# A change to a kernel

A Trainium2 kernel in raw Bass. Each change is traced through the code before it is run; then its result is given, and at the end why.

## The inputs

From the reference program:

~~~python
kernel_name = 'mk_seq_postln_d1_jaxref_r8_e00cc0'
~~~

The reference program's inputs, by name, type and shape:

~~~text
L0_attn_hidden_states: float32 [16, 256, 128]
L0_attn_in_w_cls: float32 [384, 128]
L0_attn_in_b_cls: float32 [384]
L0_attn_out_w_cls: float32 [128, 128]
L0_attn_out_b_cls: float32 [128]
L0_attn_in_w_loc: float32 [384, 128]
L0_attn_in_b_loc: float32 [384]
L0_attn_out_w_loc: float32 [128, 128]
L0_attn_out_b_loc: float32 [128]
L0_ffn_gate_w: float32 [64, 128]
L0_ffn_gate_bias: float32 [64]
L0_ffn_We_gate: float32 [64, 128, 64]
L0_ffn_We_up: float32 [64, 128, 64]
L0_ffn_We_down: float32 [64, 64, 128]
L0_ffn_Ws_gate: float32 [128, 64]
L0_ffn_Ws_up: float32 [128, 64]
L0_ffn_Ws_down: float32 [64, 128]
~~~

## The kernel

This version passes the check below. Parts that the changes do not touch are left out, as marked.

~~~python
import numpy as np
import concourse.bass as bass
from concourse import mybir
from contextlib import ExitStack
P = 128
BATCH, SEQ, E = 16, 256, 128
HEADS, DH, WIN = 16, 8, 16
NG, GH = 4, 4
TOK = BATCH * SEQ
NT = SEQ // P
QT = P - 2 * WIN
QN = [QT, QT, SEQ - 2 * QT]
NW = len(QN)
XW = QT * (NW - 1) + P
EXP, F, TOPK, NGRP, TOPG = 64, 64, 8, 8, 4
GS = EXP // NGRP
NPAIR = EXP // 2 + 1
QUARTERS = 4
QTOK = TOK // QUARTERS
SUB = 512
NSUB = QTOK // SUB
NEG = -1e30
EPS = 1e-5
ROUTE_SCALE = 2.5
SM_SCALE = 1.0 / float(np.sqrt(DH))
C_ID = 0
C_MQ = C_ID + P
C_MT = C_MQ + NW * P
C_SELM = C_MT + NW * QT
C_HEAD = C_SELM + NG * P
C_J = C_HEAD + HEADS
C_TOK = C_J + EXP + 2
C_C = C_TOK + NT * P
C_N = C_C + 3
B_QK, B_V, B_O, B_N = 0, 8 * P, 9 * P, 10 * P
W_QK = 0
W_V = W_QK + 8 * P
W_O, W_OC, W_QC, W_KC, W_VC = (W_V + P * n for n in range(1, 6))
W_G = W_VC + P
W_BQC, W_BKC, W_BVC = W_G + EXP, W_G + EXP + 1, W_G + EXP + 2
W_N = W_BVC + 1
def build(nc, x, wsmall, brows, gbias, wexp, consts, out):
    f32, f32r, bf16 = mybir.dt.float32, mybir.dt.float32r, mybir.dt.bfloat16
    ALU, ACT, AX = mybir.AluOpType, mybir.ActivationFunctionType, mybir.AxisListType
    ctx = ExitStack()
    with ctx:
        def sb(name, shape, dt=f32):
            return ctx.enter_context(nc.sbuf_tensor(name, shape, dt))
        def sem(name):
            return ctx.enter_context(nc.semaphore(name))
        def hold(eng):
            eng.sem_inc(holds, 1)
# ... lines 53 to 77 left out
        QB = sb("QB", [P, 2, NG, SEQ], f32r)
        KP = sb("KP", [P, 2, NG, XW], f32r)
        V = sb("V", [P, 2, NW, HEADS, 32])
# ... lines 81 to 126 left out
        wl = sb("wl", [P, 3, 3, P], f32r)
        wsel = sb("wsel", [P, 3, 2, F], f32r)
        SG, SU, H = (V[:].rearrange("p i w h c -> p (i w h c)")[:, NSUB * SUB * n:NSUB * SUB * (n + 1)]
                     .rearrange("p (s n) -> p s n", s=NSUB) for n in range(3))
        hh = sb("hh", [P, 3, NSUB, SUB], f32r)
        hl = sb("hl", [P, 3, NSUB, SUB], f32r)
        YT = sb("YT", [P, NSUB, SUB])
# ... lines 134 to 136 left out
        ymv = sb("ymv", [P, 4, 2])
        yve = sb("yve", [P, 4])
        yrs = sb("yrs", [P, 4])
        yo = sb("yo", [P, NSUB, 4, E])
        bank = [ctx.enter_context(nc.psum_tensor(f"bank{n}", [P, 512], f32)) for n in range(8)]
        bkF, bkB = bank[0], bank[1]
        S_bk, ST_bk = bank[2:4], bank[4:6]
        bkT, bkC = bank[6], bank[7]
        bkTb = bkT[:].bitcast(bf16)
        G_bk, U_bk, W_bk, Y_bk = bank[0:2], bank[2:4], bank[4:6], bank[6:8]
        ld_c, ld_x, ld_r, cst_ok, pool_c = sem("ld_c"), sem("ld_x"), sem("ld_r"), sem("cst_ok"), sem("pool_c")
        xfree = sem("xfree")
        xT_ps, xT_sb = sem("xT_ps"), sem("xT_sb")
        qk_ps, qk_hi, qk_sb = sem("qk_ps"), sem("qk_hi"), sem("qk_sb")
        v_ps, v_sb = sem("v_ps"), sem("v_sb")
        cu_s, cr_s = sem("cu_s"), sem("cr_s")
        s_ps, smax, m_ps, m_sb = sem("s_ps"), sem("smax"), sem("m_ps"), sem("m_sb")
        st_ps, expd, pv_ps, cn, cT_ps = sem("st_ps"), sem("expd"), sem("pv_ps"), sem("cn"), sem("cT_ps")
        b_ps = sem("b_ps")
# ... lines 156 to 158 left out
        o_ps, dveq, var_s, pw_s, x1_s = sem("o_ps"), sem("dveq"), sem("var_s"), sem("pw_s"), sem("x1_s")
        x1T_ps, x1T_sb, g_ps, th_s, wc_s, w_ps, wT_s = (sem(n) for n in (
            "x1T_ps", "x1T_sb", "g_ps", "th_s", "wc_s", "w_ps", "wT_s"))
        x1c_s, x1l_s = sem("x1c_s"), sem("x1l_s")
        holds = sem("holds")
        yq = sem("yq")
        ld_w, wh_s, wl_s, wsel_s = sem("ld_w"), sem("wh_s"), sem("wl_s"), sem("wsel_s")
        g_ps2, u_ps, w_b, sg_s, su_s, h_s, hh_s, hl_s, y_ps = (sem(n) for n in (
            "g_ps2", "u_ps", "w_b", "sg_s", "su_s", "h_s", "hh_s", "hl_s", "y_ps"))
        yT_s, yt_ps, yrr, yvar, ypw, yo_s, st_o = (sem(n) for n in (
            "yT_s", "yt_ps", "yrr", "yvar", "ypw", "yo_s", "st_o"))
        block = ctx.enter_context(nc.Block())
        NQ = 4
        NS = NW * GH
        TRIOS = NPAIR // 3
        ATQ, BKQ = 10, 17
        @block.sync
        def _(sp):
            sp.dma_start(cst[:], consts).then_inc(ld_c, 16)
            sp.dma_start(wts[:], wsmall).then_inc(ld_c, 16)
            sp.dma_start(brow[:], brows).then_inc(ld_c, 16)
            sp.dma_start(gb[:], gbias.partition_broadcast(P)).then_inc(ld_c, 16)
            xv = x.rearrange("(b t p) e -> b p t e", t=NT, p=P)
            def load_x(b, u):
                sp.dma_start(xin[:, u], xv[b]).then_inc(ld_x, 16)
            def load_residual(b):
                sp.wait_ge(xfree, b + 1)
                hold(sp)
                sp.dma_start(xres[:], xv[b]).then_inc(ld_r, 16)
            load_x(0, 0)
            sp.wait_ge(ld_x, 16)
            load_x(1, 1)
            load_residual(0)
            with sp.Fori(0, BATCH // 2 - 1) as i:
                for u in range(2):
                    sp.wait_ge(clsV, 14 * i + 7 * u + 6)
                    hold(sp)
                    load_x(2 * i + 2 + u, u)
                    load_residual(2 * i + 1 + u)
            load_residual(BATCH - 1)
            def load(j, n, pair):
                sp.wait_ge(wl_s, n)
                hold(sp)
                sp.wait_ge(ld_w, 16 * n)
                hold(sp)
                sp.dma_start(wraw[:, (j + 1) % 3], wexp[pair]).then_inc(ld_w, 16)
            ov = out.rearrange("(q t p) e -> q p t e", t=SUB // P, p=P)
            sp.dma_start(wraw[:, 0], wexp[0]).then_inc(ld_w, 16)
            def store(q, s):
                i = NSUB * q + s - NSUB
                sp.wait_ge(yo_s, i + 1)
                hold(sp)
                sp.wait_ge(st_o, 16 * i + 32)
                hold(sp)
                sp.dma_start(ov[i], yo[:, s]).then_inc(st_o, 16)
            def load_trio(q, k, stores):
                for j in range(3):
                    load(j, q * NPAIR + 3 * k + j + 1, 3 * k + j + 1)
                    if stores and j < NSUB:
                        store(q, j)
            with sp.Fori(0, TRIOS) as k:
                load_trio(0, k, False)
            with sp.Fori(1, QUARTERS) as q:
                load_trio(q, 0, False)
                load_trio(q, 1, True)
                with sp.Fori(2, TRIOS) as k:
                    load_trio(q, k, False)
            for s in range(NSUB):
                store(QUARTERS, s)
            sp.wait_ge(st_o, 16 * QUARTERS * NSUB + 32)
        @block.gpsimd
        def _(pool):
# ... lines 231 to 234 left out
            pool.memset(negmb[:], 0.0).then_inc(pool_c, 1)
            pool.memset(gtop[:], 3e38).then_inc(pool_c, 1)
            pool.memset(ctxT[:], 0.0).then_inc(pool_c, 1)
            pool.memset(cpad[:], 0.0).then_inc(pool_c, 1)
            pool.memset(neg_half[:], -0.5).then_inc(pool_c, 1)
            pool.sem_inc(x1c_s, 1)
            pool.wait_ge(pool_c, 9)
            pool.memset(V[:, :, :, :, DH:DH + 1], 1.0).then_inc(pool_c, 1)
            pool.wait_ge(pool_c, 10)
            with pool.Fori(0, BATCH) as b:
                pool.wait_ge(var_s, b + 1)
                pool.tensor_tensor(rstd[:], veps[:], neg_half[:, 0:NT], ALU.pow).then_inc(pw_s, 1)
                pool.wait_ge(x1_s, b + 1)
                pool.tensor_copy(x1_all[:, bass.ds(NT * b, NT), :], x1t[:]).then_inc(x1c_s, 1)
                pool.wait_ge(x1T_sb, 2 * b + 2)
                pool.tensor_tensor(x1Tl[:, bass.ds(SEQ * b, SEQ)], x1Tf[:],
                                   x1Th[:, bass.ds(SEQ * b, SEQ)].bitcast(f32),
                                   ALU.subtract).then_inc(x1l_s, 1)
                pool.wait_ge(wr_s, b + 1)
                pool.tensor_tensor(wn[:], wun[:], wrec[:].unsqueeze(2).broadcast_to((P, NT, EXP)),
                                   ALU.mult).then_inc(poolq, 1)
                pool.wait_ge(poolq, 3 * b + 1)
                hold(pool)
                pool.tensor_scalar(wn[:], wn[:], ROUTE_SCALE, None, ALU.mult).then_inc(poolq, 1)
                pool.wait_ge(poolq, 3 * b + 2)
                hold(pool)
                pool.tensor_copy(wcat[:, :, 0], wn[:]).then_inc(poolq, 1)
                pool.wait_ge(poolq, 3 * b + 3)
                pool.tensor_tensor(wcat[:, :, 1], wn[:], wcat[:, :, 0].bitcast(f32), ALU.subtract).then_inc(wc_s, 1)
            def low_part(j, n):
                pool.wait_ge(wh_s, n + 1)
                pool.tensor_tensor(wl[:, j], wraw[:, j], wh[:, j].bitcast(f32), ALU.subtract).then_inc(wl_s, 1)
            def low_hidden(j, s, n):
                pool.wait_ge(hh_s, NSUB * n + s + 1)
                pool.tensor_tensor(hl[:, j, s], H[:, s], hh[:, j, s].bitcast(f32),
                                   ALU.subtract).then_inc(hl_s, 1)
            pool.sem_inc(wl_s, 2)
            pool.sem_inc(hl_s, 2)
            low_part(0, 0)
            def trio(q, k, tail, start=False):
                for j in range(3):
                    n = q * NPAIR + 3 * k + j
                    if not (start and j == 0):
                        low_hidden((j + 2) % 3, 1, n - 1)
                    low_part((j + 1) % 3, n + 1)
                    low_hidden(j, 0, n)
                    if tail and j > 0:
                        inverse_out(q, j - 1)
            def inverse_out(q, s):
                pool.wait_ge(yvar, NSUB * q + s - NSUB + 1)
                pool.tensor_tensor(yrs[:], yve[:], neg_half[:], ALU.pow).then_inc(ypw, 1)
            trio(0, 0, False, True)
            with pool.Fori(1, TRIOS) as k:
                trio(0, k, False)
            with pool.Fori(1, QUARTERS) as q:
                trio(q, 0, True)
                with pool.Fori(1, TRIOS) as k:
                    trio(q, k, False)
            low_hidden(2, 1, QUARTERS * NPAIR - 1)
            for s in range(NSUB):
                inverse_out(QUARTERS, s)
        @block.scalar
        def _(act):
# ... lines 298 to 303 left out
            act.activation(brow_h[:], brow[:], ACT.Copy).then_inc(cst_ok, 1)
            act.preload_act_table(ACT.Exp)
            act.sem_inc(expd, 2)
            act.sem_inc(cu_s, 1)
            act.sem_inc(cr_s, 1)
            act.sem_inc(th_s, 1)
            act.sem_inc(wT_s, 1)
            act.sem_inc(v_sb, 1)
            def x_rows(b, u):
                act.wait_ge(xT_ps, b + 1)
                act.activation(xT[:, u, WIN:WIN + SEQ], bkF[:, 0:SEQ], ACT.Copy).then_inc(xT_sb, 1)
            def high(b, k):
                act.wait_ge(qk_ps, NQ * b + k + 1)
                act.activation(hi4[:], bkF[:], ACT.Copy).then_inc(qk_hi, 1)
            def values(b, u):
                act.wait_ge(v_ps, b + 1)
                act.activation(V[:, u, :, :, 0:DH],
                               bkF[:, 0:NW * P].rearrange("p (w h d) -> p w h d", w=NW, h=HEADS),
                               ACT.Copy).then_inc(v_sb, 1)
            def max_row(b, t):
                act.wait_ge(m_ps, NW * b + t + 1)
                act.activation(negmT[:, 0:QN[t]], bkTb[:, 0:QN[t]], ACT.Copy).then_inc(m_sb, 1)
            def exps(b, t, groups=range(GH)):
                for r in groups:
                    act.wait_ge(st_ps, NS * b + GH * t + r + 1)
                    act.activation(Pe[:, r, :, 0:QN[t]],
                                   ST_bk[r % 2][:, 0:NG * QN[t]].rearrange("p (g q) -> p g q", g=NG),
                                   ACT.Exp, scale=SM_SCALE).then_inc(expd, 1)
            def context(b, t):
                act.wait_ge(pv_ps, NW * b + t + 1)
                act.activation(cu[:, 0:NG * QN[t]], bkC[:, 0:NG * QN[t]], ACT.Copy).then_inc(cu_s, 1)
            def ctx_rows(b, t):
                act.wait_ge(cT_ps, NW * b + t + 1)
                lo = 1 if t == 0 else 0
                act.activation(ctxT[:, QT * t + lo:QT * t + QN[t]], bkT[:, lo:QN[t]],
                               ACT.Copy).then_inc(cr_s, 1)
            def x1_rows(b):
                act.wait_ge(x1T_ps, b + 1)
                act.activation(x1Tf[:], bkB[:, 0:SEQ], ACT.Copy).then_inc(x1T_sb, 1)
                act.activation(x1Th[:, bass.ds(SEQ * b, SEQ)], bkB[:, 0:SEQ], ACT.Copy).then_inc(x1T_sb, 1)
            def gate_tanh(b):
                act.wait_ge(g_ps, b + 1)
                act.activation(th[:].rearrange("p j e -> p (j e)"), bkB[:, 0:NT * EXP], ACT.Tanh,
                               scale=0.5).then_inc(th_s, 1)
            def route_rows(b):
                act.wait_ge(w_ps, b + 1)
                act.activation(wT_all[:, bass.ds(SEQ * b, SEQ)], bkB[:, 0:SEQ], ACT.Copy).then_inc(wT_s, 1)
            def batch(b, u, back, front):
                max_row(b, 0)
                if front:
                    x_rows(b + 1, 1 - u)
                exps(b, 0, range(0, 2))
                if front:
                    high(b + 1, 0)
                exps(b, 0, range(2, GH))
                max_row(b, 1)
                if back:
                    x1_rows(b - 1)
                    gate_tanh(b - 1)
                act.wait_ge(clsP, 6 * b + 1)
                act.activation(cq[:], bkB[:, 0:1], ACT.Identity, bias=wts[:, W_BQC:W_BQC + 1]).then_inc(clsA, 1)
                context(b, 0)
                exps(b, 1)
                act.wait_ge(clsV, 7 * b + 3)
                act.activation(ca[:], bkB[0:HEADS, 0:SEQ], ACT.Exp, bias=cmax[:, 1:2], scale=SM_SCALE,
                               accum_out=csum[:, 0:1]).then_inc(clsA, 1)
                if front:
                    high(b + 1, 1)
                context(b, 1)
                ctx_rows(b, 0)
                max_row(b, 2)
                if front:
                    high(b + 1, 2)
                exps(b, 2, range(0, 2))
                if front:
                    high(b + 1, 3)
                exps(b, 2, range(2, GH))
                ctx_rows(b, 1)
                if front:
                    values(b + 1, 1 - u)
                context(b, 2)
                ctx_rows(b, 2)
                if back:
                    route_rows(b - 1)
            x_rows(0, 0)
            for k in range(NQ):
                high(0, k)
            values(0, 0)
            batch(0, 0, False, True)
            with act.Fori(0, BATCH // 2 - 1) as i:
                batch(2 * i + 1, 1, True, True)
                batch(2 * i + 2, 0, True, True)
            batch(BATCH - 1, 1, True, False)
            x1_rows(BATCH - 1)
            gate_tanh(BATCH - 1)
            route_rows(BATCH - 1)
            act.preload_act_table(ACT.Silu)
            act.sem_inc(sg_s, 2)
            act.sem_inc(yT_s, 2)
            def high_part(j, n):
                act.wait_ge(ld_w, 16 * n + 16)
                act.wait_ge(y_ps, NSUB * n + 1)
                act.activation(wh[:, j], wraw[:, j], ACT.Copy).then_inc(wh_s, 1)
            def hidden(s, n):
                act.wait_ge(g_ps2, NSUB * n + s + 1)
                act.wait_ge(su_s, NSUB * n + s + 1)
                act.activation(SG[:, s], G_bk[s][:], ACT.Silu).then_inc(sg_s, 1)
            def high_hidden(j, s, n):
                act.wait_ge(h_s, NSUB * n + s + 3)
                act.activation(hh[:, j, s], H[:, s], ACT.Copy).then_inc(hh_s, 1)
            high_part(0, 0)
            def out_rows(q, s):
                act.wait_ge(y_ps, NSUB * q * NPAIR + s + 4)
                act.activation(YT[:, s], Y_bk[s][:], ACT.Copy).then_inc(yT_s, 1)
            def trio(q, k, tail, start=False):
                for j in range(3):
                    n = q * NPAIR + 3 * k + j
                    hidden(0, n)
                    if tail and j == 0:
                        out_rows(q, 0)
                    if not (start and j == 0):
                        high_hidden((j + 2) % 3, 1, n - 1)
                    high_part((j + 1) % 3, n + 1)
                    hidden(1, n)
                    if tail and j == 0:
                        out_rows(q, 1)
                    high_hidden(j, 0, n)
            trio(0, 0, False, True)
            with act.Fori(1, TRIOS) as k:
                trio(0, k, False)
            with act.Fori(1, QUARTERS) as q:
                trio(q, 0, True)
                with act.Fori(1, TRIOS) as k:
                    trio(q, k, False)
            high_hidden(2, 1, QUARTERS * NPAIR - 1)
            for s in range(NSUB):
                out_rows(QUARTERS, s)
        @block.vector
        def _(dve):
            links = {}
            def link(ins, base, chain):
                links[chain] += 1
                ins.then_inc(chain, 1)
                dve.wait_ge(chain, base + links[chain])
            dve.wait_ge(cst_ok, 6)
            dve.scalar_tensor_tensor(brow_r[:], brow_h[:].bitcast(f32), c_b[0:4], brow[:],
                                     ALU.mult, ALU.add).then_inc(cst_ok, 1)
            dve.wait_ge(pool_c, 10)
            dve.sem_inc(smax, 2)
            dve.sem_inc(cn, 1)
            dve.sem_inc(xfree, 1)
            def rows_of(b, k, u):
                dve.wait_ge(qk_hi, NQ * b + k + 1)
                g = 2 * (k % 2)
                dst, c = (QB[:, u, g:g + 2, :], c_q) if k < 2 else (KP[:, u, g:g + 2, WIN:WIN + SEQ], c_k)
                dve.scalar_tensor_tensor(dst, hi4[:].bitcast(f32).rearrange("p (a s) -> p a s", a=2), c,
                                         bkF[:].rearrange("p (a s) -> p a s", a=2),
                                         ALU.mult, ALU.add).then_inc(qk_sb, 1)
            def maxima(b, t, groups=range(GH)):
                n = QN[t]
# ... lines 464 to 473 left out
            def normalise(b, t):
                n = QN[t]
                cv = bkT[0:n, :].rearrange("p (g r c) -> p g r c", g=NG, r=GH)
                dve.wait_ge(b_ps, NW * b + t + 1)
                link(dve.reciprocal(rec[0:n], cv[:, :, :, DH]), ATQ * b, dveq)
                dve.tensor_tensor(ctxn[0:n], cv[:, :, :, 0:DH],
                                  rec[0:n].unsqueeze(3).broadcast_to((n, NG, GH, DH)), ALU.mult).then_inc(cn, 1)
            def residual(b):
                base = BKQ * b
                dve.wait_ge(o_ps, b + 1)
                dve.wait_ge(ld_r, 16 * b + 16)
                dve.tensor_tensor(rr[:].rearrange("p j e -> p (j e)"), bkB[:, 0:NT * E],
                                  xres[:].rearrange("p j e -> p (j e)"), ALU.add).then_inc(xfree, 1)
                dve.wait_ge(xfree, b + 2)
                for j in range(NT):
                    last = dve.bn_stats(st6[:, j], rr[:, j])
                link(last, base, backq)
                hold(dve)
                for j in range(NT):
                    last = dve.bn_aggr(mv[:, j], st6[:, j])
                link(last, base, backq)
                dve.tensor_scalar(veps[:], mv[:, :, 1], EPS, None, ALU.add).then_inc(var_s, 1)
            def norm1(b):
                dve.wait_ge(pw_s, b + 1)
                dve.wait_ge(x1c_s, b + 1)
                for j in range(NT):
                    last = dve.tensor_scalar(x1t[:, j], rr[:, j], mv[:, j, 0:1], rstd[:, j:j + 1],
                                             ALU.subtract, ALU.mult)
                last.then_inc(x1_s, 1)
            def group_sums(b):
                base = BKQ * b
                dve.wait_ge(th_s, b + 2)
# ... lines 506 to 512 left out
                link(dve.tensor_tensor(gs[:], g8[:, :, :, 0], g8[:, :, :, 1], ALU.add), base, backq)
            def keep_groups(b):
                base = BKQ * b
                hold(dve)
# ... lines 517 to 525 left out
                link(dve.scalar_tensor_tensor(msk[:].rearrange("p j (a s) -> p j a s", a=NGRP),
                                              gout[:].unsqueeze(3).broadcast_to((P, NT, NGRP, GS)), NEG,
                                              sc[:].rearrange("p j (a s) -> p j a s", a=NGRP),
                                              ALU.mult, ALU.add), base, backq)
            def top_experts(b):
                base = BKQ * b
                hold(dve)
# ... lines 533 to 540 left out
                link(dve.tensor_tensor(wun[:], sg[:], sel[:], ALU.mult), base, backq)
            def inverse_sums(b):
                base = BKQ * b
                link(dve.reduce_sum(wsum[:], wun[:], AX.X), base, backq)
                link(dve.tensor_scalar(wsum[:], wsum[:], 1e-20, None, ALU.add), base, backq)
                dve.reciprocal(wrec[:], wsum[:]).then_inc(wr_s, 1)
            def cls_max(b):
                dve.wait_ge(clsP, 6 * b + 3)
                link(dve.tensor_reduce(cmax[:, 0:1], bkB[0:HEADS, 0:SEQ], AX.X, ALU.max, negate=True), ATQ * b, dveq)
                dve.tensor_scalar(cmax[:, 1:2], cmax[:, 0:1], SM_SCALE, None, ALU.mult).then_inc(clsV, 1)
            def cls_probs(b):
                dve.wait_ge(clsA, 2 * b + 2)
                link(dve.reciprocal(csum[:, 1:2], csum[:, 0:1]), ATQ * b, dveq)
                dve.tensor_scalar(ca[:], ca[:], csum[:, 1:2], None, ALU.mult).then_inc(clsV, 1)
            def cls_ctx(b):
                dve.wait_ge(clsP, 6 * b + 6)
                link(dve.tensor_tensor(cmm[:], bkB[:, 0:HEADS], head_mask, ALU.mult), ATQ * b, dveq)
                link(dve.reduce_sum(cctx[:], cmm[:], AX.X), ATQ * b, dveq)
                dve.tensor_tensor(cpad[:, 0:1], cctx[:], wts[:, W_BVC:W_BVC + 1], ALU.add).then_inc(clsV, 1)
            def cls_copy(b, k, dst, cols):
                dve.wait_ge(clsP, 6 * b + k)
                dve.tensor_copy(dst, bkB[:, 0:cols]).then_inc(clsV, 1)
            def batch(b, u, back, front):
                links[dveq] = links[backq] = 0
                maxima(b, 0, range(2, GH))
                maxima(b, 1)
                if back:
                    residual(b - 1)
                    norm1(b - 1)
                if front:
                    rows_of(b + 1, 0, 1 - u)
                maxima(b, 2)
                dve.wait_ge(clsA, 2 * b + 1)
                dve.tensor_scalar(qblk[:], head_mask, cq[:, 0:1], None, ALU.mult).then_inc(clsV, 1)
                if back:
                    group_sums(b - 1)
                cls_copy(b, 2, cqt[:], HEADS)
                normalise(b, 0)
                cls_max(b)
                cls_probs(b)
                if front:
                    rows_of(b + 1, 1, 1 - u)
                if back:
                    keep_groups(b - 1)
                cls_copy(b, 4, cat[:].rearrange("p j h -> p (j h)"), NT * HEADS)
                if front:
                    rows_of(b + 1, 2, 1 - u)
                cls_copy(b, 5, cxb[:], HEADS)
                normalise(b, 1)
                if back:
                    top_experts(b - 1)
                if front:
                    rows_of(b + 1, 3, 1 - u)
                if back:
                    inverse_sums(b - 1)
                cls_ctx(b)
                if front:
                    maxima(b + 1, 0, range(0, 2))
                normalise(b, 2)
                assert links[dveq] == ATQ and links[backq] in (0, BKQ), links
            for k in range(NQ):
                rows_of(0, k, 0)
            maxima(0, 0, range(0, 2))
            batch(0, 0, False, True)
            with dve.Fori(0, BATCH // 2 - 1) as i:
                batch(2 * i + 1, 1, True, True)
                batch(2 * i + 2, 0, True, True)
            batch(BATCH - 1, 1, True, False)
            links[backq] = 0
            for part in (residual, norm1, group_sums, keep_groups, top_experts, inverse_sums):
                part(BATCH - 1)
            dve.wait_ge(x1c_s, BATCH + 1)
            dve.sem_inc(su_s, 2)
            dve.sem_inc(h_s, 2)
            dve.sem_inc(yrr, 2)
            dve.sem_inc(st_o, 32)
            def hidden(s, n, routed):
                c = NSUB * n + s
                dve.wait_ge(sg_s, c + 3)
                dve.wait_ge(u_ps, c + 1)
                dve.tensor_tensor(SU[:, s], SG[:, s], U_bk[s][:], ALU.mult).then_inc(su_s, 1)
                dve.wait_ge(su_s, c + 3)
                dve.wait_ge(hl_s, c + 1)
                if routed is None:
                    dve.tensor_copy(H[:, s], SU[:, s]).then_inc(h_s, 1)
                else:
                    dve.wait_ge(w_b, routed + s + 1)
                    dve.tensor_tensor(H[:, s], SU[:, s], W_bk[s][:], ALU.mult).then_inc(h_s, 1)
            YL = 2
            def select(j, pair):
                dve.tensor_copy(wsel[:, (j + 1) % 3], jsel[:, bass.ds(2 * pair, 2)].unsqueeze(2)
                                .broadcast_to((P, 2, F))).then_inc(wsel_s, 1)
            def add_x1(q, s):
                i = NSUB * q + s - NSUB
                dve.wait_ge(yt_ps, i + 1)
                dve.tensor_tensor(yr[:, s], W_bk[s][:].rearrange("p (t e) -> p t e", e=E),
                                  x1_all[:, bass.ds((SUB // P) * i, SUB // P), :], ALU.add).then_inc(yrr, 1)
            def statistics(q, s):
# ... lines 639 to 649 left out
            def finish(q, s):
                i = NSUB * q + s - NSUB
                dve.wait_ge(ypw, i + 1)
                dve.wait_ge(st_o, 16 * i + 16)
                for t in range(SUB // P):
                    last = dve.tensor_scalar(yo[:, s, t], yr[:, s, t], ymv[:, t, 0:1], yrs[:, t:t + 1],
                                             ALU.subtract, ALU.mult)
                last.then_inc(yo_s, 1)
                dve.wait_ge(yo_s, i + 1)
                hold(dve)
            def quarter(q, tail):
                for s in range(NSUB):
                    hidden(s, q * NPAIR, None)
                    if s == 0:
                        select(0, 0)
                if tail:
                    for s in range(NSUB):
                        add_x1(q, s)
                for j in (1, 2):
                    for s in range(NSUB):
                        hidden(s, q * NPAIR + j, q * NSUB * (NPAIR - 1) + NSUB * (j - 1))
                        if s == 0:
                            select(j, j)
                        if tail:
                            (statistics, finish)[s](q, j - 1)
                with dve.Fori(1, TRIOS) as k:
                    for j in range(3):
                        for s in range(NSUB):
                            hidden(s, q * NPAIR + 3 * k + j,
                                   q * NSUB * (NPAIR - 1) + NSUB * 3 * (k - 1) + NSUB * (j + 2))
                            if s == 0:
                                select(j, 3 * k + j)
            quarter(0, False)
            with dve.Fori(1, QUARTERS) as q:
                quarter(q, True)
            for s in range(NSUB):
                add_x1(QUARTERS, s)
            for s in range(NSUB):
                statistics(QUARTERS, s)
                finish(QUARTERS, s)
        @block.tensor
        def _(pe):
            def mm(o, a, b_, first, last):
                return pe.matmul(o, a, b_, start=first, stop=last)
            pe.wait_ge(cst_ok, 7)
            pe.wait_ge(pool_c, 10)
            def x_rows(b, u):
                pe.wait_ge(ld_x, 16 * b + 16)
                pe.wait_ge(v_sb, b + 1)
                for j in range(NT):
                    last = pe.transpose(bkF[:, P * j:P * (j + 1)], xin[:, u, j], ident)
                last.then_inc(xT_ps, 1)
            def project(b, u, k):
                if k == 0:
                    pe.wait_ge(xT_sb, b + 1)
                else:
                    pe.wait_ge(qk_sb, NQ * b + k)
                for m in range(2):
# ... lines 708 to 712 left out
            def values(b, u):
                pe.wait_ge(qk_sb, NQ * b + NQ)
                for t in range(NW):
                    o = bkF[:, P * t:P * (t + 1)]
                    mm(o, ones_r[:, 0:P], brow_r[0:2, B_V:B_V + P], True, False)
                    last = mm(o, xT[:, u, QT * t:QT * t + P], wts[:, W_V:W_V + P], False, True)
                last.then_inc(v_ps, 1)
# ... lines 720 to 732 left out
            def max_rows(b, t):
                n = QN[t]
                pe.wait_ge(mb_s, NW * b + t + 1)
                if t != 1:
                    pe.wait_ge(cr_s, NW * b + (1 if t == 0 else 2))
                hold(pe)
                pe.transpose(bkTb[:, 0:n], negmb[0:n].rearrange("p r c -> p (r c)"),
# ... lines 740 to 777 left out
            def ctx_t(b, t):
                n = QN[t]
                pe.wait_ge(cn, NW * b + t + 2)
                hold(pe)
                pe.transpose(bkT[:, 0:n], ctxn[0:n].rearrange("p g r d -> p (g r d)"),
                             ident[0:n, 0:n]).then_inc(cT_ps, 1)
            def out_proj(b):
                pe.wait_ge(cr_s, NW * (b + 1) + 1)
                pe.wait_ge(clsV, 7 * b + 7)
                pe.wait_ge(wT_s, b + 1)
                for j in range(NT):
                    o = bkB[:, P * j:P * (j + 1)]
                    mm(o, tok_r[:, j], brow_r[:, B_O:B_O + P], True, False)
                    if j == 0:
                        mm(o, cpad[:], wts[:, W_OC:W_OC + P], False, False)
                    last = mm(o, ctxT[:, P * j:P * (j + 1)], wts[:, W_O:W_O + P], False, True)
                last.then_inc(o_ps, 1)
            def x1_rows(b):
                pe.wait_ge(x1_s, b + 1)
                for j in range(NT):
                    last = pe.transpose(bkB[:, P * j:P * (j + 1)], x1t[:, j], ident)
                last.then_inc(x1T_ps, 1)
            def gate(b):
                pe.wait_ge(x1T_sb, 2 * b + 2)
                for j in range(NT):
                    last = mm(bkB[:, EXP * j:EXP * (j + 1)], x1Tf[:, P * j:P * (j + 1)],
                              wts[:, W_G:W_G + EXP], True, True)
                last.then_inc(g_ps, 1)
            def route_rows(b, cls):
                pe.wait_ge(wc_s, b + 1)
                if cls:
                    pe.wait_ge(clsV, 7 * b + 14)
                for j in range(NT):
                    last = pe.transpose(bkB[:, P * j:P * (j + 1)],
                                        wcat[:, j].bitcast(f32).rearrange("p a e -> p (a e)"), ident)
                last.then_inc(w_ps, 1)
            def cls_q(b, u):
                pe.wait_ge(th_s, b + 1)
                mm(bkB[:, 0:1], wts[:, W_QC:W_QC + P], xT[:, u, WIN:WIN + 1], True, True).then_inc(clsP, 1)
            def cls_qk(b):
                pe.wait_ge(clsV, 7 * b + 1)
                mm(bkB[:, 0:HEADS], wts[:, W_KC:W_KC + P], qblk[:], True, True).then_inc(clsP, 1)
            def cls_scores(b, u):
                pe.wait_ge(clsV, 7 * b + 2)
                mm(bkB[0:HEADS, 0:SEQ], cqt[:], xT[:, u, WIN:WIN + SEQ], True, False)
                mm(bkB[0:HEADS, 0:SEQ], qblk[:], wts[:, W_BKC:W_BKC + 1].broadcast_to((P, SEQ)),
                   False, True).then_inc(clsP, 1)
            def cls_t(b):
                pe.wait_ge(clsV, 7 * b + 4)
                hold(pe)
                for j in range(NT):
                    last = pe.transpose(bkB[:, HEADS * j:HEADS * (j + 1)], ca[:, P * j:P * (j + 1)],
                                        ident[0:HEADS, 0:HEADS])
                last.then_inc(clsP, 1)
            def cls_mean(b, u):
                pe.wait_ge(clsV, 7 * b + 5)
                for j in range(NT):
                    last = mm(bkB[:, 0:HEADS], xin[:, u, j], cat[:, j], j == 0, j == NT - 1)
                last.then_inc(clsP, 1)
            def cls_ctx(b):
                pe.wait_ge(clsV, 7 * b + 6)
                mm(bkB[:, 0:HEADS], wts[:, W_VC:W_VC + P], cxb[:], True, True).then_inc(clsP, 1)
            def batch(b, u, back, front):
                scores(b, u, 1, range(0, 2))
                if back:
                    out_proj(b - 1)
                max_rows(b, 0)
                scores(b, u, 1, range(2, GH))
                if front:
                    x_rows(b + 1, 1 - u)
                scores_t(b, u, 0, range(0, 2))
                if front:
                    project(b + 1, 1 - u, 0)
                scores_t(b, u, 0, range(2, GH))
                max_rows(b, 1)
                if back:
                    x1_rows(b - 1)
                scores(b, u, 2, range(0, 2))
                if back:
                    gate(b - 1)
                scores(b, u, 2, range(2, GH))
                cls_q(b, u)
                pv(b, u, 0)
                scores_t(b, u, 1, range(0, 2))
                cls_qk(b)
                by_queries(b, 0)
                scores_t(b, u, 1, range(2, GH))
                cls_scores(b, u)
                if front:
                    project(b + 1, 1 - u, 1)
                pv(b, u, 1)
                ctx_t(b, 0)
                cls_t(b)
                if front:
                    project(b + 1, 1 - u, 2)
                max_rows(b, 2)
                cls_mean(b, u)
                by_queries(b, 1)
                scores_t(b, u, 2, range(0, 2))
                if front:
                    project(b + 1, 1 - u, 3)
                scores_t(b, u, 2, range(2, GH))
                ctx_t(b, 1)
                cls_ctx(b)
                if front:
                    values(b + 1, 1 - u)
                pv(b, u, 2)
                if front:
                    scores(b + 1, 1 - u, 0, range(0, 2))
                by_queries(b, 2)
                if front:
                    scores(b + 1, 1 - u, 0, range(2, GH))
                ctx_t(b, 2)
                if back:
                    route_rows(b - 1, True)
            x_rows(0, 0)
            for k in range(NQ):
                project(0, 0, k)
            values(0, 0)
            scores(0, 0, 0)
            batch(0, 0, False, True)
            with pe.Fori(0, BATCH // 2 - 1) as i:
                batch(2 * i + 1, 1, True, True)
                batch(2 * i + 2, 0, True, True)
            batch(BATCH - 1, 1, True, False)
            out_proj(BATCH - 1)
            x1_rows(BATCH - 1)
            gate(BATCH - 1)
            route_rows(BATCH - 1, False)
            pe.wait_ge(wT_s, BATCH + 1)
            pe.wait_ge(x1l_s, BATCH)
            pe.wait_ge(smax, NS * BATCH + 2)
            pe.wait_ge(cn, NW * BATCH + 1)
            pe.sem_inc(y_ps, 5)
            def gate_up(j, s, q, n):
                c = NSUB * n + s
                xs = bass.ds(QTOK * q + SUB * s, SUB)
                pe.wait_ge(sg_s, c + 1)
                if s == 0:
                    pe.wait_ge(wl_s, n + 3)
                mm(G_bk[s][:], wh[:, j, 0], x1Th[:, xs], True, False)
                mm(G_bk[s][:], wh[:, j, 0], x1Tl[:, xs], False, False)
                mm(G_bk[s][:], wl[:, j, 0], x1Th[:, xs], False, True).then_inc(g_ps2, 1)
                pe.wait_ge(su_s, c + 1)
                mm(U_bk[s][:], wh[:, j, 1], x1Th[:, xs], True, False)
                mm(U_bk[s][:], wh[:, j, 1], x1Tl[:, xs], False, False)
                mm(U_bk[s][:], wl[:, j, 1], x1Th[:, xs], False, True).then_inc(u_ps, 1)
            def shares(j, s, q, n, tail):
                pe.wait_ge(h_s, NSUB * n + s + 1)
                if s == 0:
                    pe.wait_ge(wsel_s, n)
                if tail:
                    pe.wait_ge(yrr, NSUB * q + s + 1)
                mm(W_bk[s][:], wsel[:, j].rearrange("p a f -> p (a f)"),
                   wT_all[:, bass.ds(QTOK * q + SUB * s, SUB)], True, True).then_inc(w_b, 1)
            def down(j, s, q, n, first, last):
                c = NSUB * n + s
                if first:
                    pe.wait_ge(yT_s, NSUB * q + s + 1)
                pe.wait_ge(hh_s, c + 1)
                mm(Y_bk[s][:], wh[:, j, 2], hh[:, j, s], first, False)
                mm(Y_bk[s][:], wl[:, j, 2], hh[:, j, s], False, False)
                pe.wait_ge(hl_s, c + 3)
                mm(Y_bk[s][:], wh[:, j, 2], hl[:, j, s], False, last).then_inc(y_ps, 1)
            def by_tokens(q, s):
                pe.wait_ge(yT_s, NSUB * q + s + 1)
                pe.wait_ge(h_s, NSUB * NPAIR * q + s + 1)
                for t in range(SUB // P):
                    last = pe.transpose(W_bk[s][:, P * t:P * (t + 1)], YT[:, s, P * t:P * (t + 1)], ident)
                last.then_inc(yt_ps, 1)
            def quarter(q, tail):
                n0 = q * NPAIR
                for s in range(NSUB):
                    gate_up(0, s, q, n0)
                    if tail:
                        down(2, s, q, n0 - 1, False, True)
                if tail:
                    by_tokens(q, 0)
                for j in (1, 2):
                    for s in range(NSUB):
                        gate_up(j, s, q, n0 + j)
                        if tail and j == 1 and s == 0:
                            by_tokens(q, 1)
                        shares(j, s, q, n0 + j, tail and j == 1)
                        down(j - 1, s, q, n0 + j - 1, j == 1, False)
                with pe.Fori(1, TRIOS) as k:
                    for j in range(3):
                        n = q * NPAIR + 3 * k + j
                        for s in range(NSUB):
                            gate_up(j, s, q, n)
                            shares(j, s, q, n, False)
                            down((j + 2) % 3, s, q, n - 1, False, False)
            quarter(0, False)
            with pe.Fori(1, QUARTERS) as q:
                quarter(q, True)
            for s in range(NSUB):
                down(2, s, QUARTERS, QUARTERS * NPAIR - 1, False, True)
            for s in range(NSUB):
                by_tokens(QUARTERS, s)
def layouts(a):
    def f(n):
        return np.ascontiguousarray(np.asarray(a[n]))
# ... lines 980 to 983 left out
    br = np.zeros((4, B_N), np.float32)
    for part in range(2):
        for g in range(NG):
            for r in range(GH):
                h = NG * g + r
                rows = slice(part * e + DH * h, part * e + DH * (h + 1))
                for c in range(3):
                    at = P * (NG * part + g) + 32 * r + DH * c
                    ws[:, W_QK + at:W_QK + at + DH] = wl_[rows].T
                    br[0:2, B_QK + at:B_QK + at + DH] = bl[rows]
# ... lines 994 to 1003 left out
    br[2:4, B_O:B_O + P] = f("L0_attn_out_b_cls")
    we = np.zeros((NPAIR + 1, P, 3, P), np.float32)
    for at in (0, NPAIR):
        we[at, :, 0, :F], we[at, :, 1, :F], we[at, :F, 2] = f("L0_ffn_Ws_gate"), f("L0_ffn_Ws_up"), f("L0_ffn_Ws_down")
    for i, n in enumerate(("L0_ffn_We_gate", "L0_ffn_We_up")):
        we[1:NPAIR, :, i] = f(n).reshape(EXP // 2, 2, P, F).transpose(0, 2, 1, 3).reshape(EXP // 2, P, P)
    we[1:NPAIR, :, 2] = f("L0_ffn_We_down").reshape(EXP // 2, P, P)
    return {"x": f("L0_attn_hidden_states").reshape(TOK, E), "wsmall": ws, "brows": br,
            "gbias": f("L0_ffn_gate_bias"), "wexp": we, "consts": constants()}
# ... lines 1013 to 1036 left out
def kernel(**inputs):
# ... lines 1038 to 1041 left out
    args = [nc.dram_tensor(f"in_{n}", a.shape, mybir.dt.float32, kind="ExternalInput").ap()
            for n, a in arrays.items()]
    args.append(nc.dram_tensor("out_0", (TOK, E), mybir.dt.float32, kind="ExternalOutput").ap())
# ... lines 1045 to 1048 left out
~~~

## The check

Each version is built for the chip and then run in the instruction-level simulator with its race detector on. The run must end, and the outputs must be finite and agree with the reference within bounds. A version can fail by a data race, a semaphore race, a deadlock, NaN or inf, wrong values, a read of memory that it has not written, or a refusal by the build. The simulator fills memory that was never written with NaN and refuses most reads of bytes that still belong to an earlier tile.

## Change 1, to the kernel above

~~~diff
--- before.py
+++ after.py
@@ -143,7 +143,7 @@
         S_bk, ST_bk = bank[2:4], bank[4:6]
         bkT, bkC = bank[6], bank[7]
         bkTb = bkT[:].bitcast(bf16)
-        G_bk, U_bk, W_bk, Y_bk = bank[0:2], bank[2:4], bank[4:6], bank[6:8]
+        G_bk, U_bk, W_bk, Y_bk = (bank[0], bank[2]), (bank[3], bank[4]), (bank[5], bkB), bank[6:8]
         ld_c, ld_x, ld_r, cst_ok, pool_c = sem("ld_c"), sem("ld_x"), sem("ld_r"), sem("cst_ok"), sem("pool_c")
         xfree = sem("xfree")
         xT_ps, xT_sb = sem("xT_ps"), sem("xT_sb")
@@ -241,15 +241,17 @@
             pool.wait_ge(pool_c, 9)
             pool.memset(V[:, :, :, :, DH:DH + 1], 1.0).then_inc(pool_c, 1)
             pool.wait_ge(pool_c, 10)
-            with pool.Fori(0, BATCH) as b:
+            def layernorm1(b):
                 pool.wait_ge(var_s, b + 1)
                 pool.tensor_tensor(rstd[:], veps[:], neg_half[:, 0:NT], ALU.pow).then_inc(pw_s, 1)
                 pool.wait_ge(x1_s, b + 1)
                 pool.tensor_copy(x1_all[:, bass.ds(NT * b, NT), :], x1t[:]).then_inc(x1c_s, 1)
+            def low_x1(b):
                 pool.wait_ge(x1T_sb, 2 * b + 2)
                 pool.tensor_tensor(x1Tl[:, bass.ds(SEQ * b, SEQ)], x1Tf[:],
                                    x1Th[:, bass.ds(SEQ * b, SEQ)].bitcast(f32),
                                    ALU.subtract).then_inc(x1l_s, 1)
+            def expert_shares(b):
                 pool.wait_ge(wr_s, b + 1)
                 pool.tensor_tensor(wn[:], wun[:], wrec[:].unsqueeze(2).broadcast_to((P, NT, EXP)),
                                    ALU.mult).then_inc(poolq, 1)
@@ -268,16 +270,25 @@
                 pool.wait_ge(hh_s, NSUB * n + s + 1)
                 pool.tensor_tensor(hl[:, j, s], H[:, s], hh[:, j, s].bitcast(f32),
                                    ALU.subtract).then_inc(hl_s, 1)
+            with pool.Fori(0, BATCH - 1) as b:
+                layernorm1(b)
+                low_x1(b)
+                expert_shares(b)
             pool.sem_inc(wl_s, 2)
             pool.sem_inc(hl_s, 2)
             low_part(0, 0)
+            layernorm1(BATCH - 1)
             def trio(q, k, tail, start=False):
                 for j in range(3):
                     n = q * NPAIR + 3 * k + j
                     if not (start and j == 0):
                         low_hidden((j + 2) % 3, 1, n - 1)
                     low_part((j + 1) % 3, n + 1)
+                    if start and j == 2:
+                        expert_shares(BATCH - 1)
                     low_hidden(j, 0, n)
+                    if start and j == 0:
+                        low_x1(BATCH - 1)
                     if tail and j > 0:
                         inverse_out(q, j - 1)
             def inverse_out(q, s):
@@ -393,17 +404,15 @@
             with act.Fori(0, BATCH // 2 - 1) as i:
                 batch(2 * i + 1, 1, True, True)
                 batch(2 * i + 2, 0, True, True)
-            batch(BATCH - 1, 1, True, False)
-            x1_rows(BATCH - 1)
-            gate_tanh(BATCH - 1)
-            route_rows(BATCH - 1)
-            act.preload_act_table(ACT.Silu)
-            act.sem_inc(sg_s, 2)
-            act.sem_inc(yT_s, 2)
             def high_part(j, n):
                 act.wait_ge(ld_w, 16 * n + 16)
                 act.wait_ge(y_ps, NSUB * n + 1)
                 act.activation(wh[:, j], wraw[:, j], ACT.Copy).then_inc(wh_s, 1)
+            high_part(0, 0)
+            batch(BATCH - 1, 1, True, False)
+            act.preload_act_table(ACT.Silu)
+            act.sem_inc(sg_s, 2)
+            act.sem_inc(yT_s, 2)
             def hidden(s, n):
                 act.wait_ge(g_ps2, NSUB * n + s + 1)
                 act.wait_ge(su_s, NSUB * n + s + 1)
@@ -411,7 +420,6 @@
             def high_hidden(j, s, n):
                 act.wait_ge(h_s, NSUB * n + s + 3)
                 act.activation(hh[:, j, s], H[:, s], ACT.Copy).then_inc(hh_s, 1)
-            high_part(0, 0)
             def out_rows(q, s):
                 act.wait_ge(y_ps, NSUB * q * NPAIR + s + 4)
                 act.activation(YT[:, s], Y_bk[s][:], ACT.Copy).then_inc(yT_s, 1)
@@ -425,9 +433,13 @@
                         high_hidden((j + 2) % 3, 1, n - 1)
                     high_part((j + 1) % 3, n + 1)
                     hidden(1, n)
+                    if start and j < 2:
+                        (x1_rows, gate_tanh)[j](BATCH - 1)
                     if tail and j == 0:
                         out_rows(q, 1)
                     high_hidden(j, 0, n)
+                    if start and j == 2:
+                        route_rows(BATCH - 1)
             trio(0, 0, False, True)
             with act.Fori(1, TRIOS) as k:
                 trio(0, k, False)
@@ -607,14 +619,12 @@
                 batch(2 * i + 2, 0, True, True)
             batch(BATCH - 1, 1, True, False)
             links[backq] = 0
-            for part in (residual, norm1, group_sums, keep_groups, top_experts, inverse_sums):
-                part(BATCH - 1)
-            dve.wait_ge(x1c_s, BATCH + 1)
+            residual(BATCH - 1)
             dve.sem_inc(su_s, 2)
             dve.sem_inc(h_s, 2)
             dve.sem_inc(yrr, 2)
             dve.sem_inc(st_o, 32)
-            def hidden(s, n, routed):
+            def hidden(s, n, routed, alone=False):
                 c = NSUB * n + s
                 dve.wait_ge(sg_s, c + 3)
                 dve.wait_ge(u_ps, c + 1)
@@ -625,7 +635,7 @@
                     dve.tensor_copy(H[:, s], SU[:, s]).then_inc(h_s, 1)
                 else:
                     dve.wait_ge(w_b, routed + s + 1)
-                    dve.tensor_tensor(H[:, s], SU[:, s], W_bk[s][:], ALU.mult).then_inc(h_s, 1)
+                    dve.tensor_tensor(H[:, s], SU[:, s], W_bk[0 if alone else s][:], ALU.mult).then_inc(h_s, 1)
             YL = 2
             def select(j, pair):
                 dve.tensor_copy(wsel[:, (j + 1) % 3], jsel[:, bass.ds(2 * pair, 2)].unsqueeze(2)
@@ -658,6 +668,8 @@
                 dve.wait_ge(yo_s, i + 1)
                 hold(dve)
             def quarter(q, tail):
+                if not tail:
+                    norm1(BATCH - 1)
                 for s in range(NSUB):
                     hidden(s, q * NPAIR, None)
                     if s == 0:
@@ -667,9 +679,12 @@
                         add_x1(q, s)
                 for j in (1, 2):
                     for s in range(NSUB):
-                        hidden(s, q * NPAIR + j, q * NSUB * (NPAIR - 1) + NSUB * (j - 1))
+                        hidden(s, q * NPAIR + j, q * NSUB * (NPAIR - 1) + NSUB * (j - 1), not tail)
                         if s == 0:
                             select(j, j)
+                        if not tail:
+                            for part in (((), (group_sums,)), ((keep_groups, top_experts, inverse_sums), ()))[j - 1][s]:
+                                part(BATCH - 1)
                         if tail:
                             (statistics, finish)[s](q, j - 1)
                 with dve.Fori(1, TRIOS) as k:
@@ -691,6 +706,7 @@
         def _(pe):
             def mm(o, a, b_, first, last):
                 return pe.matmul(o, a, b_, start=first, stop=last)
+            pe.sem_inc(y_ps, 5)
             pe.wait_ge(cst_ok, 7)
             pe.wait_ge(pool_c, 10)
             def x_rows(b, u):
@@ -901,14 +917,10 @@
                 batch(2 * i + 2, 0, True, True)
             batch(BATCH - 1, 1, True, False)
             out_proj(BATCH - 1)
-            x1_rows(BATCH - 1)
-            gate(BATCH - 1)
-            route_rows(BATCH - 1, False)
-            pe.wait_ge(wT_s, BATCH + 1)
-            pe.wait_ge(x1l_s, BATCH)
+            pe.wait_ge(x1l_s, BATCH // QUARTERS)
+            pe.wait_ge(wT_s, BATCH)
             pe.wait_ge(smax, NS * BATCH + 2)
             pe.wait_ge(cn, NW * BATCH + 1)
-            pe.sem_inc(y_ps, 5)
             def gate_up(j, s, q, n):
                 c = NSUB * n + s
                 xs = bass.ds(QTOK * q + SUB * s, SUB)
@@ -922,13 +934,14 @@
                 mm(U_bk[s][:], wh[:, j, 1], x1Th[:, xs], True, False)
                 mm(U_bk[s][:], wh[:, j, 1], x1Tl[:, xs], False, False)
                 mm(U_bk[s][:], wl[:, j, 1], x1Th[:, xs], False, True).then_inc(u_ps, 1)
-            def shares(j, s, q, n, tail):
-                pe.wait_ge(h_s, NSUB * n + s + 1)
+            def shares(j, s, q, n, tail, alone=False):
+                o = W_bk[0] if alone else W_bk[s]
+                pe.wait_ge(h_s, NSUB * n + s + (2 if alone else 1))
                 if s == 0:
                     pe.wait_ge(wsel_s, n)
                 if tail:
                     pe.wait_ge(yrr, NSUB * q + s + 1)
-                mm(W_bk[s][:], wsel[:, j].rearrange("p a f -> p (a f)"),
+                mm(o[:], wsel[:, j].rearrange("p a f -> p (a f)"),
                    wT_all[:, bass.ds(QTOK * q + SUB * s, SUB)], True, True).then_inc(w_b, 1)
             def down(j, s, q, n, first, last):
                 c = NSUB * n + s
@@ -953,13 +966,21 @@
                         down(2, s, q, n0 - 1, False, True)
                 if tail:
                     by_tokens(q, 0)
+                else:
+                    x1_rows(BATCH - 1)
                 for j in (1, 2):
                     for s in range(NSUB):
                         gate_up(j, s, q, n0 + j)
                         if tail and j == 1 and s == 0:
                             by_tokens(q, 1)
-                        shares(j, s, q, n0 + j, tail and j == 1)
+                        shares(j, s, q, n0 + j, tail and j == 1, not tail)
+                        if not tail and j == 1 and s == 0:
+                            gate(BATCH - 1)
                         down(j - 1, s, q, n0 + j - 1, j == 1, False)
+                if not tail:
+                    route_rows(BATCH - 1, False)
+                    pe.wait_ge(wT_s, BATCH + 1)
+                    pe.wait_ge(x1l_s, BATCH)
                 with pe.Fori(1, TRIOS) as k:
                     for j in range(3):
                         n = q * NPAIR + 3 * k + j
~~~

### Trace

1. The hunks in order.
 - Banks: G becomes banks 0 and 2, U banks 3 and 4, W bank 5 and bkB (bank 1), Y stays banks 6 and 7.
 - Pool: the batch body is split into `layernorm1`, `low_x1` and `expert_shares`. Batches 0..14 loop, and batch 15's parts go between `low_part(0, 0)` and the first trio's steps.
 - ACT: `high_part(0, 0)` runs before batch 15; `x1_rows`, `gate_tanh` and `route_rows` of batch 15 move into the first trio.
 - DVE: after batch 15 only `residual(15)` remains. `wait_ge(x1c_s, BATCH + 1)` goes. `norm1` and the routing parts move into `quarter(0)`, and `hidden` gains `alone`, reading `W_bk[0]`.
 - PE: `sem_inc(y_ps, 5)` moves to the front. The entry waits become `x1l_s >= 4` and `wT_s >= 16`. `shares` gains `alone`. `x1_rows`, `gate` and `route_rows` of batch 15 move into quarter 0, followed by the two full waits.

2. Do the re-dealt banks still have readers when PE enters the experts? Banks 2 and 3 were S banks: `smax >= NS*16+2` covers the last maxima. Banks 4 and 5 were ST banks read by `exps` on ACT. `out_proj(15)` waits `cr_s >= 49`, which is the initial 1 plus 48 `ctx_rows`. ACT is strict FIFO per the Trainium skill's PSUM page, and `ctx_rows(15, 2)` follows every `exps` of batch 15. The same wait covers bank 6 and the earlier `context` read of bank 7. Bank 0's readers finished before scores and `pv` of batch 15 used their results. Entry is ordered.

3. Early weights: `high_part(0, 0)` needs `ld_w >= 16` and `y_ps >= 1`; PE supplies 5 at its start and SP loads `wraw[:, 0]` after the loads of batch 15. Those loads need `xfree >= 16`, which comes from `residual(14)` inside DVE's batch 15. Could that be a cycle, since ACT waits for `ld_w` before its own batch 15? `residual(14)` needs `o_ps >= 15`, from `out_proj(14)` in PE's batch 15, which waits `wT_s >= 15`, `clsV >= 105`, `cr_s >= 46`: all from ACT work of batch 14 or earlier. Before it, DVE runs `maxima(15, 0..1)` and PE runs `scores(15, u, 1, range(0, 2))`; their bodies are left out, but the printed dependence of S banks is on `smax`, a DVE count. `residual(14)` also needs `ld_r >= 240`, from `load_residual(14)`, gated by `xfree >= 15` and by `clsV` of batch 13 at most. So SP reaches the weight load without ACT's batch 15, as far as the printed lines show.

4. Quarter 0 tokens are 0..1023, or batches 0..3. `x1l_s >= 4` covers x1Tl, and through Pool's wait on `x1T_sb` also x1Th. `wT_s >= 16` covers wT_all of batches 0..14. Batch 15's columns are first needed in quarter 3, after `wT_s >= 17` and `x1l_s >= 16`.

5. The removed `x1c_s >= 17`: `norm1(15)` waits 16, so x1_all of batches 0..14 is ordered. Batch 15's copy is read only in `add_x1(4, s)`; Pool's later `hl_s` increments, which DVE waits on, follow the copy. By the GPSIMD page, an instruction completes only when all eight cores do, so that copy has landed.

6. Deadlock in the first trio. DVE `norm1(15)` needs `pw_s >= 16`, from Pool after `low_part(0, 0)`, whose `wh_s >= 1` is early. Then x1_s=16 frees PE `x1_rows` and Pool's copy. ACT j=0 runs hidden(0,0), high_part(1,1), hidden(1,0), x1_rows, giving x1T_sb=32. PE `shares(1,0)` with n=1 needs h_s>=4, met by c=0,1. `gate(15)` needs x1T_sb>=32: met. `down(0,0)` needs hl_s>=3, from Pool after ACT's high_hidden: met.

7. Next, `shares(1,1)`, c=3, needs h_s>=5. DVE hidden c=2 needs sg_s>=5 and w_b>=1: both available. ACT `gate_tanh` follows `g_ps` 16, already issued by PE. `group_sums` gets th_s=17. At n=2, `shares(2,0)` needs h_s>=6 and `shares(2,1)` needs h_s>=7, given by c=3 and c=4. DVE then gives wr_s=16 after c=4, Pool gives wc_s=16, PE `route_rows`, ACT wT_s=17. No cycle appears.

8. bkB: residual's read precedes `norm1`, hence x1_s; the two ACT copies precede x1T_sb=32 and thus `gate`; `gate_tanh` precedes th_s=17, wr_s, wc_s and `route_rows`; its reader precedes wT_s=17. W_bk[1] is first written in the Fori. That bank is clean.

9. Bank 5 under `alone`: h_s starts at 2, so hidden number c leaves c+3. `shares` number c waits `NSUB*n+s+2` = c+2, which is the completion of hidden c-1, the last reader of the single bank. c=3: waits 5, hidden 2 leaves 5. c=5: waits 7, hidden 4 leaves 7. Inside the first trio the single bank is safe.

10. What happens at the boundary into `with pe.Fori(1, TRIOS) as k`? At k=1, j=0, s=0: n=3, c=6, alone is False. The wait is `h_s >= 2*3+0+1` = 7, which is hidden 4. The destination is `W_bk[0]`, bank 5. The last reader of bank 5 is hidden c=5 (`hidden(1, 2, ..., True)`), whose read is `W_bk[0 if alone else s]` = `W_bk[0]`. It leaves h_s=8. The wait is one short.

11. Does another wait close it? DVE's order is hidden 4, `select(2, 2)`, keep_groups, top_experts, inverse_sums, hidden 5.
 - `wsel_s >= 3` comes from `select(2, 2)`, before hidden 5.
 - `wc_s >= 16` derives from inverse_sums, before hidden 5.
 - `wT_s >= 17` follows ACT's `high_hidden(2, 0, 2)`, which needs h_s>=7 only.
 - `gate_up(0, 0, 0, 3)` needs sg_s>=7 and su_s>=7, both from c=4; hidden 5 raises su_s to 8.
 - `wl_s >= 6` comes from `low_part(0, 3)`, which needs wh_s>=4; ACT's `high_part(0, 3)` needs y_ps>=7, from the two downs of n=0.
 - `x1l_s >= 16` is batch 15's `low_x1`, earlier still.
 None depends on hidden 5's multiply. PE's `start=True` write of bank 5 and DVE's read of bank 5 are unordered. The PSUM page also makes such simultaneous use a bank collision.

12. Later in the loop: c=7 goes to bkB and waits 8; c=8 goes to bank 5 and waits 9, its reader hidden 6 leaves 9. Only the boundary is short. In time the route detour may give DVE its turn first, so values might come out right, but no semaphore says so.

13. Bodies left out (group_sums, keep_groups, top_experts, scores, maxima) cannot add a PE wait between those two accesses. No certain hang or wrong value was found. The forecast is an unordered PE write against a DVE read of bank 5 at the entry of quarter 0's loop, reported as a data race.

Verdict before the run: it fails with a data race (chance of passing: 10 in 100).

### Result

The version failed with a data race.

~~~text
PsumBankConflict: PSUM bank conflict (core 0): PE WRITE(bank5) and the earlier DVE READ(bank5) both use PSUM bank 5, partitions 0-31, and nothing orders them: the earlier instruction is DVE instruction #1328 and engine PE is only synchronized with DVE instructions through #1326.
Prior Instruction I-2321 : DVE TensorTensor wait:S[w_b]>=4 out=[dt.float32@V_set+2560:[[3072, 128], [1, 512]]] in=[dt.float32@V_set+1536:[[3072, 128], [1, 512]], dt.float32@bank5_set:[[512, 128], [1, 512]]] op=AluOpType.mult  update:S[h_s]++1
Current Instruction I-4616 :  PE Matmult wait:S[wsel_s]>=R[PE_tmp_4597] out=[dt.float32@bank5_set:[[512, 128], [1, 512]]] in=[dt.float32r@wT_all_set:[[4096, 128], [1, 512]], dt.float32r@wsel_set:[[384, 128], [1, 128]]] start_tensor_calc=True stop_tensor_calc=True tile_size=(128, 128) tile_position=(0, 0)  update:S[w_b]++1
~~~

## Why change 1 failed

Another version passed the same check. Against the failing version (the hunks that bear on the fault; 2 others are left out):

~~~diff
--- before.py
+++ after.py
@@ -667,6 +668,13 @@
                 last.then_inc(yo_s, 1)
                 dve.wait_ge(yo_s, i + 1)
                 hold(dve)
+            def trio(q, k, alone):
+                for j in range(3):
+                    for s in range(NSUB):
+                        hidden(s, q * NPAIR + 3 * k + j,
+                               q * NSUB * (NPAIR - 1) + NSUB * 3 * (k - 1) + NSUB * (j + 2), alone)
+                        if s == 0:
+                            select(j, 3 * k + j)
             def quarter(q, tail):
                 if not tail:
                     norm1(BATCH - 1)
@@ -687,13 +695,10 @@
                                 part(BATCH - 1)
                         if tail:
                             (statistics, finish)[s](q, j - 1)
-                with dve.Fori(1, TRIOS) as k:
-                    for j in range(3):
-                        for s in range(NSUB):
-                            hidden(s, q * NPAIR + 3 * k + j,
-                                   q * NSUB * (NPAIR - 1) + NSUB * 3 * (k - 1) + NSUB * (j + 2))
-                            if s == 0:
-                                select(j, 3 * k + j)
+                if not tail:
+                    trio(q, 1, True)
+                with dve.Fori(1 if tail else 2, TRIOS) as k:
+                    trio(q, k, False)
             quarter(0, False)
             with dve.Fori(1, QUARTERS) as q:
                 quarter(q, True)
@@ -958,6 +963,15 @@
                 for t in range(SUB // P):
                     last = pe.transpose(W_bk[s][:, P * t:P * (t + 1)], YT[:, s, P * t:P * (t + 1)], ident)
                 last.then_inc(yt_ps, 1)
+            def trio(q, k, alone):
+                for j in range(3):
+                    n = q * NPAIR + 3 * k + j
+                    for s in range(NSUB):
+                        gate_up(j, s, q, n)
+                        shares(j, s, q, n, False, alone)
+                        down((j + 2) % 3, s, q, n - 1, False, False)
+                    if alone and j == 0:
+                        route_rows(BATCH - 1, False)
             def quarter(q, tail):
                 n0 = q * NPAIR
                 for s in range(NSUB):
@@ -978,16 +992,12 @@
                             gate(BATCH - 1)
                         down(j - 1, s, q, n0 + j - 1, j == 1, False)
                 if not tail:
-                    route_rows(BATCH - 1, False)
+                    trio(q, 1, True)
+                    pe.wait_ge(h_s, NSUB * (n0 + 6) + 2)
                     pe.wait_ge(wT_s, BATCH + 1)
                     pe.wait_ge(x1l_s, BATCH)
-                with pe.Fori(1, TRIOS) as k:
-                    for j in range(3):
-                        n = q * NPAIR + 3 * k + j
-                        for s in range(NSUB):
-                            gate_up(j, s, q, n)
-                            shares(j, s, q, n, False)
-                            down((j + 2) % 3, s, q, n - 1, False, False)
+                with pe.Fori(1 if tail else 2, TRIOS) as k:
+                    trio(q, k, False)
             quarter(0, False)
             with pe.Fori(1, QUARTERS) as q:
                 quarter(q, True)
~~~

The DVE instruction is hidden number 5: `w_b`>=4 is 2+1+1, and its operands are the s=1 slices. With `alone` it reads `W_bk[0]`, bank 5, and leaves `h_s` at 8.

The PE instruction, with its register-valued `wsel_s` wait, is the s=0 `shares` of the Fori, first met at n=3. It also writes bank 5, but with `alone` false it waits only for `h_s` >= 2·3+0+1 = 7, which hidden 4 leaves. Nothing else that PE has waited for by then follows hidden 5's multiply. `wc_s` and `wT_s` come from `inverse_sums`, which DVE issues before hidden 5. That agrees with the message's sync through #1326 against #1328; the naming of #1326 is likely.

The rule comes from the code: a single bank needs a wait one higher than alternating banks.

The repair's `trio(q, 1, True)` makes n=3 wait for 8. At the new boundary `pe.wait_ge(h_s, NSUB * (n0 + 6) + 2)` asks for 14, exactly what hidden 11 leaves, before alternation starts. This cures it.

The result on a chip could be wrong too. The PSUM page says a TensorE write beside a VectorE read of one bank and quadrant raises an error and spoils reads. An earlier write would also overwrite shares. Whether timing lets them meet was not run.

The trace in hindsight. The forecast was right, by the right cause. Steps 10 and 11 decided it: wait 7 against the 8 that hidden 5 leaves, and no other wait covering the multiply. The message names the same pair.

Step 3 is false where it says "all from ACT work of batch 14 or earlier": `clsV` >= 105 is counted up by DVE, whose `cls_ctx(14)` leaves 105. The no-cycle conclusion stands, since that DVE work precedes batch 15.

Steps 2 and 3 lean on left-out bodies of maxima and scores. Step 12's "values might come out right" is a guess that the result does not settle. The run stopped at the conflict, so the no-deadlock findings are shown by it only up to there.

To carry over. When code that shares one PSUM bank hands over to code that alternates two, compute the first alternating write's wait and check that it covers the last reader of the shared bank.
